# A change to a kernel

A Trainium2 kernel in raw Bass. Each change is traced through the code before it is run; then its result is given, and at the end why.

## The inputs

From the reference program:

~~~python
kernel_name = 'mk_perceiver_d2_seqx_r8_890e76'
~~~

The reference program's inputs, by name, type and shape:

~~~text
x: float32 [32, 64, 256]
ctx_512: float32 [32, 1601, 64]
L0_xattn_Wq: float32 [2048, 256]
L0_xattn_w_kc_q: float32 [16, 128, 192]
L0_xattn_w_kc_kv: float32 [16, 128, 64]
L0_xattn_W_qr: float32 [16, 192, 64]
L0_xattn_W_kr: float32 [16, 64, 64]
L0_xattn_Wo: float32 [256, 2048]
L0_attn_w_qkv: float32 [768, 256]
L0_attn_b_qkv: float32 [768]
L0_attn_w_out: float32 [256, 256]
L0_attn_b_out: float32 [256]
L0_ffn_Wr: float32 [16, 256]
L0_ffn_br: float32 [16]
L0_ffn_W1: float32 [1024, 256]
L0_ffn_W2: float32 [256, 1024]
L1_xattn_Wq: float32 [256, 256]
L1_xattn_Wkv_expand: float32 [512, 64]
L1_xattn_Wout: float32 [256, 256]
L1_attn_Wq: float32 [256, 2048]
L1_attn_bq: float32 [2048]
L1_attn_Wk: float32 [256, 128]
L1_attn_bk: float32 [128]
L1_attn_Wv: float32 [256, 128]
L1_attn_bv: float32 [128]
L1_attn_Wo: float32 [2048, 256]
L1_attn_bo: float32 [256]
L1_ffn_Wr: float32 [256, 8]
L1_ffn_We: float32 [8, 256, 256]
L1_ffn_be: float32 [8, 256]
~~~

## The kernel

This version passes the check below. Parts that the changes do not touch are left out, as marked.

~~~python
from contextlib import ExitStack
import concourse.bass as bass
from concourse import mybir
ALU = mybir.AluOpType
ACT = mybir.ActivationFunctionType
AX = mybir.AxisListType
F32 = mybir.dt.float32
F16 = mybir.dt.float16
I32 = mybir.dt.int32
P = 128
B, S, D = 32, 64, 256
L, DC = 1601, 64
H = 16
TOK = B * S
NT = TOK // P
KT = -(-L // P)
KEYS = KT * P
FULL_P = L // KT
QC = H * S
HH = H // 2
UNITS = 2 * KT
CH = 416
NCH = KEYS // CH
QT = QC // P
MAXES = QT * NCH
MR = 3
RING = 7
GT = 4
NG = NT // GT
GTOK = GT * P
EPS = 1e-5
FIRST_U = (6, 7)
LAST_U = 22
TURN_U = (2, 3)
SUMS_U, SPREAD_U, OUT_U = 8, 11, 15
SLOTS = [[(u, place) for u in range(FIRST_U[j], LAST_U + 1) for place in range(2) if place == 0 or u % 2 == 1] for j in range(2)]
def chunks_in(j, u, place):
    return [n for n in range(MAXES) if SLOTS[j][n * len(SLOTS[j]) // MAXES] == (u, place)]
class Steps:
    def __init__(self, engine, sem, base=0):
        self.engine, self.sem, self.base, self.n = engine, sem, base, 0
    def then(self, instruction, passed=None):
        instruction.then_inc(self.sem, 1)
        self.n += 1
        self.engine.wait_ge(self.sem, self.base + self.n)
        if passed:
            self.engine.sem_inc(passed, 1)
LN_STEPS = 14
def layernorm_rows(dve, steps, x_tiles, out_tiles, stats, mv, half_var, root, work, passed=None):
    n = len(x_tiles)
    for t in range(n - 1):
# ... lines 52 to 68 left out
def part_one(nc, a, x_res, ident, own, own_in):
    with ExitStack() as ctx:
        def sb(name, shape, dt=F32):
            return ctx.enter_context(nc.sbuf_tensor(name, shape, dt))
        def sem(name):
            return ctx.enter_context(nc.semaphore(name))
# ... lines 75 to 81 left out
        q_shift = [sb(f"q_shift{j}", [P, H, S], F16) for j in range(2)]
# ... lines 83 to 87 left out
        def load(sp, b, j):
            src = a["ctx"][bass.ds(b, 1), :, :].rearrange("a l d -> (a l) d")
            sp.dma_start(raw[j][0:FULL_P, :, :], src[0:FULL_P * KT, :].rearrange("(p t) d -> p t d", t=KT)).then_inc(keys_in[j], 16)
            sp.dma_start(raw[j][FULL_P:P, :, :], src[L - (P - FULL_P) * KT:L, :].rearrange("(p t) d -> p t d", t=KT)).then_inc(keys_in[j], 16)
        def load_ahead(sp):
            sp.dma_start(cos[:, :, :], a["cos"]).then_inc(consts_in, 16)
            sp.dma_start(sin[:, :, :], a["sin"]).then_inc(consts_in, 16)
            sp.dma_start(ident16[:, :], a["ident16"]).then_inc(consts_in, 16)
            sp.dma_start(pick[:, :, :], a["pick"]).then_inc(consts_in, 16)
            sp.dma_start(unpick[:, :, :], a["unpick"]).then_inc(consts_in, 16)
            for j in range(2):
                sp.dma_start(k_low[j][DC:P, :], a["k_rows"]).then_inc(consts_in, 16)
                sp.dma_start(q_shift[j][DC:P, :, :], a["q_rows"]).then_inc(consts_in, 16)
            for b in range(2):
                load(sp, b, b)
# ... lines 103 to 115 left out
        held = sb("held", [P, 512])
        inv = sb("inv", [P, P])
        mixed = sb("mixed", [P, HH, 2, S])
        s_bank = [ctx.enter_context(nc.psum_tensor(f"s_bank{k}", [P, 512], F32)) for k in range(2)]
        m_bank = [ctx.enter_context(nc.psum_tensor(f"m_bank{k}", [P, 512], F32)) for k in range(MR)]
        v_bank = ctx.enter_context(nc.psum_tensor("v_bank", [P, 512], F32))
        w_bank = [ctx.enter_context(nc.psum_tensor(f"w_bank{k}", [P, 512], F32)) for k in range(2)]
# ... lines 123 to 125 left out
        query_ready = sem("query_ready")
        query_high = sem("query_high")
        query_low = sem("query_low")
        stacked = sem("stacked")
        turned_ready = sem("turned_ready")
        key_high = sem("key_high")
        key_low = sem("key_low")
        chunk_ready = sem("chunk_ready")
        chunk_max = sem("chunk_max")
        max_steps = sem("max_steps")
        shift_known = sem("shift_known")
        shift_ready = sem("shift_ready")
        shift_placed = sem("shift_placed")
        score_ready = sem("score_ready")
        exp_done = sem("exp_done")
        value_done = sem("value_done")
        held_done = sem("held_done")
        sum_added = sem("sum_added")
        sum_ready = sem("sum_ready")
        inverted = sem("inverted")
        spread_ready = sem("spread_ready")
        doubled = sem("doubled")
        kv_filled = sem("kv_filled")
        norm_done = sem("norm_done")
        out_ready = sem("out_ready")
        x_added = sem("x_added")
        block = ctx.enter_context(nc.Block())
        def walk(engine, first, step):
            first()
            step(0, True, False)
            with engine.Fori(1, NT - 1) as i:
                step(i, False, False)
            step(NT - 1, False, True)
        @block.sync
        def _(sp):
            def step(i, is_first, is_last):
                for j in range(2):
                    if not is_last:
                        sp.wait_ge(rope_done, 2 * i + j + 1)
                        load(sp, 2 * i + j + 2, j)
            load_own(sp, a, own, own_in)
            walk(sp, lambda: None, step)
            sp.wait_ge(own_in, 16 * len(OWN))
        @block.gpsimd
        def _(pool):
            def step(i, is_first, is_last):
                for j in range(2):
                    b = 2 * i + j
                    for k in range(1, KT):
                        pool.wait_ge(exp_done, UNITS * b + 2 * k + 2)
                        if k == 1:
                            if not is_first:
                                pool.wait_ge(sum_ready, b - 1)
                            before = probs[0]
                        else:
                            pool.wait_ge(sum_added, (KT - 1) * b + k - 1)
                            before = sums[j]
                        pool.tensor_tensor(sums[j][:, :, :], before[:, :, :], probs[k % RING][:, :, :], ALU.add).then_inc(sum_added, 1)
            walk(pool, lambda: None, step)
        @block.scalar
        def _(act):
            def query_copy(tile):
                for piece in range(2):
                    act.wait_ge(query_ready, 2 * tile + piece + 1)
                    if not (isinstance(tile, int) and tile == 0):
                        act.wait_ge(stacked, 2 * tile)
                    act.activation(q_hi[:, 4 * piece:4 * piece + 4, :].rearrange("p a t -> p (a t)"), w_bank[piece][:, :], ACT.Copy).then_inc(query_high, 1)
            def key_copy(b, j, n):
                w = min(4 * P, KEYS - 512 * n)
                act.wait_ge(turned_ready, 4 * b + n + 1)
                act.activation(k_high[j][:, 512 * n:512 * n + w], w_bank[n % 2][:, 0:w], ACT.Copy).then_inc(key_high, 1)
            def double(b, j):
                act.wait_ge(rope_done, b + 1)
                act.activation(kv_pair[:, :, 1, :], kv_pair[:, :, 0, :], ACT.Copy).then_inc(doubled, 1)
            def fill_kv(b, j, first_use=False):
                if not first_use:
                    act.wait_ge(value_done, KT * (b - 1))
                act.activation(kv[j][:, :, :], kv_pair[:, :, 0, :], ACT.Copy).then_inc(kv_filled, 1)
            def shift_copy(b, j):
                for c in range(2):
                    act.wait_ge(shift_ready, 2 * b + c + 1)
                    act.activation(q_shift[j][DC:DC + 2, 8 * c:8 * c + 8, :].rearrange("p h s -> p (h s)"), w_bank[c][0:2, :], ACT.Copy).then_inc(shift_placed, 1)
            def first():
                act.wait_ge(consts_in, 16 * 9)
                query_copy(0)
                double(0, 0)
                fill_kv(0, 0, first_use=True)
                for n in range(4):
                    key_copy(0, 0, n)
                shift_copy(0, 0)
            def step(i, is_first, is_last):
                for j in range(2):
                    b = 2 * i + j
                    ahead = not (is_last and j == 1)
                    if ahead:
                        double(b + 1, 1 - j)
                    for u in range(UNITS):
                        k, half = divmod(u, 2)
                        act.wait_ge(score_ready, UNITS * b + u + 1)
                        if half == 0 and not (is_first and j == 0 and k < RING):
                            last = k - RING
                            batch = b
                            if last < 0:
                                last = max(t for t in range(k, KT, RING))
                                batch = b - 1
                            act.wait_ge(value_done, KT * batch + last + 1)
                            act.wait_ge(sum_added, (KT - 1) * batch + max(last, 1))
                        act.activation(probs[k % RING][:, half, :], s_bank[u % 2][:, :], ACT.Exp).then_inc(exp_done, 1)
                        if ahead:
                            if j == 1 and u == 1:
                                query_copy(i + 1)
                            if u == 1:
                                fill_kv(b + 1, 1 - j, first_use=is_first and j == 0)
                            if u == 24:
                                shift_copy(b + 1, 1 - j)
                            if 0 <= u - TURN_U[j] < 4:
                                key_copy(b + 1, 1 - j, u - TURN_U[j])
                    act.wait_ge(value_done, KT * (b + 1))
                    if not (is_first and j == 0):
                        act.wait_ge(norm_done, b)
                    act.activation(held[:, :], v_bank[:, :], ACT.Copy).then_inc(held_done, 1)
            walk(act, first, step)
        @block.vector
        def _(dve):
            def rope(b, j):
                dve.wait_ge(keys_in[j], 32 * ((b - j) // 2 + 1) if isinstance(b, int) else 16 * (b - j) + 32)
                if not (isinstance(b, int) and b == 0):
                    dve.wait_ge(turned_ready, 4 * b)
                    dve.wait_ge(kv_filled, b)
                dve.tensor_tensor(kv_pair[:, :, 0, :], raw[j][:, :, :], cos[:, :, :], ALU.mult).then_inc(rope_products, 1)
                dve.tensor_tensor(turned[:, :, 0:32], raw[j][:, :, 32:64], sin[:, :, 0:32], ALU.mult).then_inc(rope_products, 1)
                dve.tensor_tensor(turned[:, :, 32:64], raw[j][:, :, 0:32], sin[:, :, 32:64], ALU.mult).then_inc(rope_products, 1)
                dve.wait_ge(rope_products, 3 * b + 3)
                dve.tensor_tensor(kv_pair[:, :, 0, :], kv_pair[:, :, 0, :], turned[:, :, :], ALU.add).then_inc(rope_done, 1)
            def query_lows(tile):
                for piece in range(2):
                    dve.wait_ge(query_high, 2 * tile + piece + 1)
                    hi = q_hi[:, 4 * piece:4 * piece + 4, :].rearrange("p a t -> p (a t)")
                    lo = q_lo[:, 4 * piece:4 * piece + 4, :].rearrange("p a t -> p (a t)")
                    dve.tensor_tensor(lo, w_bank[piece][:, :], hi, ALU.subtract).then_inc(query_low, 1)
            def stack(b, j):
                if not (isinstance(b, int) and b < 2):
                    dve.wait_ge(score_ready, UNITS * (b - 1))
                dve.wait_ge(query_low, 2 * (b // 2) + 2 if isinstance(b, int) else b - j + 2)
                for e in range(2):
                    src = slice(DC * e, DC * e + DC)
                    dve.tensor_copy(q_both[j][0:DC, e::2, :], q_hi[src, :, S * j:S * j + S])
                    dve.tensor_copy(q_shift[j][0:DC, e::2, :], q_hi[src, :, S * j:S * j + S])
                    last = dve.tensor_copy(q_both[j][DC:P, e::2, :], q_lo[src, :, S * j:S * j + S])
                last.then_inc(stacked, 1)
            def key_lows(b, j):
                for n in range(4):
                    w = min(4 * P, KEYS - 512 * n)
                    dve.wait_ge(key_high, 4 * b + n + 1)
                    dve.tensor_tensor(k_low[j][0:DC, 512 * n:512 * n + w], w_bank[n % 2][0:DC, 0:w], k_high[j][0:DC, 512 * n:512 * n + w], ALU.subtract).then_inc(key_low, 1)
            def chunk(b, n):
                dve.wait_ge(chunk_ready, MAXES * b + n + 1)
                dve.tensor_reduce(maxes[:, n // NCH, n % NCH:n % NCH + 1], m_bank[n % MR][:, 0:CH], AX.X, ALU.max).then_inc(chunk_max, 1)
            def shift(b):
                dve.wait_ge(chunk_max, MAXES * (b + 1))
                dve.tensor_reduce(neg_max[:, :], maxes[:, :, :], AX.X, ALU.max, negate=True).then_inc(max_steps, 1)
                dve.wait_ge(max_steps, 2 * b + 1)
                dve.tensor_copy(neg_max2[:, :, 0], neg_max[:, :]).then_inc(max_steps, 1)
                dve.wait_ge(max_steps, 2 * b + 2)
                dve.tensor_tensor(neg_max2[:, :, 1], neg_max[:, :], neg_max2[:, :, 0], ALU.subtract).then_inc(shift_known, 1)
            def invert(b):
                dve.wait_ge(sum_ready, b + 1)
                dve.reciprocal(inv[0:QT, :], w_bank[0][0:QT, 0:P]).then_inc(inverted, 1)
            def normalise(b, j, tile):
                dve.wait_ge(spread_ready, b + 1)
                dve.wait_ge(held_done, b + 1)
                if j == 0 and not (isinstance(b, int) and b == 0):
                    dve.wait_ge(out_ready, tile)
                dve.tensor_tensor(mixed[:, :, j, :], held[:, :].rearrange("p (h s) -> p h s", h=HH),
                                  w_bank[1][:, :].rearrange("p (h s) -> p h s", h=HH), ALU.mult).then_inc(norm_done, 1)
            def add_out(tile):
                dve.wait_ge(out_ready, tile + 1)
                xt = x_res[:, bass.ds(tile, 1), :].rearrange("p a d -> p (a d)")
                dve.tensor_tensor(xt, w_bank[0][:, 0:D], xt, ALU.add).then_inc(x_added, 1)
            def first():
                dve.memset(inv[:, :], 0.0).then_inc(const_made, 1)
                dve.wait_ge(consts_in, 16 * 9)
                rope(0, 0)
                query_lows(0)
                stack(0, 0)
                key_lows(0, 0)
                for n in range(MAXES):
                    chunk(0, n)
                shift(0)
                rope(1, 1)
            def step(i, is_first, is_last):
                for j in range(2):
                    b = 2 * i + j
                    ahead = not (is_last and j == 1)
                    behind = not (is_first and j == 0)
                    if ahead:
                        if j == 1:
                            query_lows(i + 1)
                        stack(b + 1, 1 - j)
                        key_lows(b + 1, 1 - j)
                    for u in range(UNITS):
                        if ahead:
                            for n in chunks_in(j, u, 0) + chunks_in(j, u, 1):
                                chunk(b + 1, n)
                        if behind and u == SUMS_U:
                            invert(b - 1)
                        if behind and u == SPREAD_U:
                            normalise(b - 1, 1 - j, i)
                        if u == OUT_U and j == 0 and not is_first:
                            add_out(i - 1)
                    if ahead:
                        shift(b + 1)
                    if not is_last:
                        rope(b + 2, j)
            walk(dve, first, step)
            invert(B - 1)
            normalise(B - 1, 1, NT - 1)
            add_out(NT - 1)
        @block.tensor
        def _(pe):
            def queries(tile, after):
                for piece in range(2):
                    after(piece)
                    for pair in range(4):
                        for c in range(2):
                            h = 8 * piece + 2 * pair
                            last = pe.matmul(w_bank[piece][:, P * pair:P * pair + P],
                                             to_query[:, c, h:h + 2, :].rearrange("p h d -> p (h d)"),
                                             y_cols[:, c, bass.ds(tile * P, P)], start=(c == 0), stop=(c == 1))
                    last.then_inc(query_ready, 1)
            def turn_keys(b, j, n):
                for t in range(4 * n, min(4 * n + 4, KT)):
                    last = pe.transpose(w_bank[n % 2][:, P * (t % 4):P * (t % 4) + P],
                                        kv_pair[:, t, :, :].rearrange("p a d -> p (a d)"), ident[:, :])
                last.then_inc(turned_ready, 1)
            def chunk(b, j, n, first_batch=False):
                if n >= MR:
                    pe.wait_ge(chunk_max, MAXES * b + n - MR + 1)
                elif not first_batch:
                    pe.wait_ge(chunk_max, MAXES * b)
                g, c = divmod(n, NCH)
                pe.matmul(m_bank[n % MR][:, 0:CH], q_both[j][:, 2 * g:2 * g + 2, :].rearrange("p h s -> p (h s)"),
                          k_high[j][:, CH * c:CH * c + CH], start=True, stop=True).then_inc(chunk_ready, 1)
            def shift_rows(b, j):
                pe.wait_ge(shift_known, b + 1)
                for c in range(2):
                    for g in range(4 * c, 4 * c + 4):
                        last = pe.matmul(w_bank[c][0:2, P * (g % 4):P * (g % 4) + P], neg_max2[:, g, :], ident16[:, :], start=True, stop=True)
                    last.then_inc(shift_ready, 1)
            def score(b, j, u):
                t, half = divmod(u, 2)
                keys = slice(P * t, P * t + P)
                cols = slice(8 * half, 8 * half + 8)
                pe.matmul(s_bank[u % 2][:, :], k_high[j][:, keys], q_both[j][:, cols, :].rearrange("p h s -> p (h s)"), start=True, stop=False)
                pe.matmul(s_bank[u % 2][:, :], k_low[j][:, keys], q_shift[j][:, cols, :].rearrange("p h s -> p (h s)"), start=False, stop=True).then_inc(score_ready, 1)
            def values(b, j, t):
                for half in range(2):
                    last = pe.matmul(v_bank[DC * half:DC * half + DC, :], kv[j][:, t, :], probs[t % RING][:, half, :],
                                     start=(t == 0), stop=(t == KT - 1))
                last.then_inc(value_done, 1)
            def add_keys(b, j):
                pe.wait_ge(sum_added, (KT - 1) * (b + 1))
                for g in range(QT):
                    last = pe.matmul(w_bank[0][0:QT, 0:P], pick[:, g, :], sums[j][:, g // 4, P * (g % 4):P * (g % 4) + P], start=(g == 0), stop=(g == QT - 1))
                last.then_inc(sum_ready, 1)
            def spread_inverse(b):
                pe.wait_ge(inverted, b + 1)
                for g in range(QT // 2):
                    last = pe.matmul(w_bank[1][:, P * g:P * g + P], unpick[:, g, :], inv[:, :], start=True, stop=True)
                last.then_inc(spread_ready, 1)
            def project(tile):
                pe.wait_ge(norm_done, 2 * tile + 2)
                for h in range(HH):
                    last = pe.matmul(w_bank[0][:, 0:D], mixed[:, h, :, :].rearrange("p j s -> p (j s)"), to_out[:, h, :], start=(h == 0), stop=(h == HH - 1))
                last.then_inc(out_ready, 1)
            def first():
                pe.wait_ge(consts_in, 16 * 9)
                queries(0, lambda piece: None)
                pe.wait_ge(doubled, 1)
                for n in range(4):
                    if n < 2:
                        pe.wait_ge(query_low, n + 1)
                    else:
                        pe.wait_ge(key_low, n - 1)
                    turn_keys(0, 0, n)
                pe.wait_ge(key_high, 4)
                pe.wait_ge(stacked, 1)
                for n in range(MAXES):
                    chunk(0, 0, n, first_batch=True)
                pe.wait_ge(key_low, 4)
                shift_rows(0, 0)
                pe.wait_ge(const_made, 1)
            def step(i, is_first, is_last):
                for j in range(2):
                    b = 2 * i + j
                    nb = b + 1
                    ahead = not (is_last and j == 1)
                    behind = not (is_first and j == 0)
                    pe.wait_ge(shift_placed, 2 * b + 2)
                    for u in range(UNITS):
                        if not (is_first and j == 0 and u < 2):
                            pe.wait_ge(exp_done, UNITS * b + u - 1)
                        score(b, j, u)
                        if ahead and j == 1 and u == 0:
                            queries(i + 1, lambda piece: None)
                        if ahead and 0 <= u - TURN_U[j] < 4:
                            n = u - TURN_U[j]
                            if n == 0:
                                pe.wait_ge(doubled, nb + 1)
                            if n < 2:
                                if j == 1:
                                    pe.wait_ge(query_low, 2 * (i + 1) + n + 1)
                            else:
                                pe.wait_ge(key_low, 4 * nb + n - 1)
                            turn_keys(nb, 1 - j, n)
                        if ahead:
                            for n in chunks_in(j, u, 0):
# ... lines 443 to 448 left out
                        if u % 2 == 1 and t >= 1:
                            pe.wait_ge(exp_done, UNITS * b + 2 * t)
                            if t == 1:
                                if behind:
                                    pe.wait_ge(held_done, b)
                                pe.wait_ge(kv_filled, b + 1)
                            values(b, j, t - 1)
# ... lines 456 to 458 left out
                            add_keys(b - 1, 1 - j)
                        if behind and u == SPREAD_U:
                            if ahead:
                                pe.wait_ge(key_low, 4 * nb + 4)
                            spread_inverse(b - 1)
                        if ahead:
                            for n in chunks_in(j, u, 1):
                                if n < NCH:
                                    pe.wait_ge(key_high, 4 * nb + (CH * (n + 1) - 1) // 512 + 1)
                                chunk(nb, 1 - j, n)
                        if u == OUT_U and j == 0 and not is_first:
                            project(i - 1)
                        if ahead and u == 24:
                            if j == 0 and not is_first:
                                pe.wait_ge(x_added, i)
                            elif behind:
                                pe.wait_ge(norm_done, b)
                            shift_rows(nb, 1 - j)
                    pe.wait_ge(exp_done, UNITS * (b + 1))
                    values(b, j, KT - 1)
            walk(pe, first, step)
            pe.wait_ge(norm_done, B - 1)
            add_keys(B - 1, 1)
            spread_inverse(B - 1)
            project(NT - 1)
def fold(nc, a, x_res, ident, to_query, to_out, y_cols, load_ahead):
    HG = 8
    with ExitStack() as ctx:
        def sb(name, shape, dt=F32):
            return ctx.enter_context(nc.sbuf_tensor(name, shape, dt))
        def sem(name):
            return ctx.enter_context(nc.semaphore(name))
        wq = sb("wq", [P, H, D])
        wkc = sb("wkc", [96, 2, H, P])
# ... lines 493 to 504 left out
        bank = [ctx.enter_context(nc.psum_tensor(f"fold_bank{k}", [P, 512], F32)) for k in range(8)]
# ... lines 506 to 522 left out
        FB = 4
        @block.sync
        def _(sp):
            def load_x(g):
                tiles = slice(GT * g, GT * g + GT)
                sp.dma_start(x_res[:, tiles, :], a["x"].rearrange("(t p) d -> p t d", p=P)[:, tiles, :]).then_inc(x_in[g], 16)
            sp.dma_start(wqr[:, :, :], a["wqr"]).then_inc(key_weights_in, 16)
            sp.dma_start(wkr[:, :, :], a["wkr"]).then_inc(key_weights_in, 16)
            sp.dma_start(ident[:, :], a["ident"]).then_inc(ident_in, 16)
            load_x(0)
            sp.dma_start(wkc[:, :, :, :], a["wkc"]).then_inc(wkc_in, 16)
            load_x(1)
            sp.dma_start(wq[:, :, :], a["wq"]).then_inc(wq_in, 16)
            load_x(2)
            load_x(3)
            sp.dma_start(wkv[:, :, :], a["wkv"]).then_inc(out_weights_in, 16)
            sp.dma_start(wo[:, :, :], a["wo"]).then_inc(out_weights_in, 16)
            load_ahead(sp)
        @block.tensor
        def _(pe):
            def turn_rows(g):
                pe.wait_ge(rows_ready, g + 1)
                for c in range(2):
                    if g >= 2:
                        pe.wait_ge(cols_copied, 2 * (g - 2) + c + 1)
                    out = bank[FB + (2 * g + c) % 4]
                    for t in range(GT):
                        last = pe.transpose(out[:, P * t:P * t + P], y[:, g, t, P * c:P * c + P], ident[:, :])
                    last.then_inc(cols_ready, 1)
            pe.wait_ge(key_weights_in, 32)
            n = 0
            def begin():
                if n >= FB:
                    pe.wait_ge(job_copied, n - FB + 1)
                return bank[n % FB]
            for c in range(2):
                for g in range(2):
                    out = begin()
                    for h in range(HG):
                        last = pe.matmul(out[0:96, DC * h:DC * h + DC], wqr[:, HG * g + h, 96 * c:96 * c + 96], wkr[:, HG * g + h, :], start=True, stop=True)
                    last.then_inc(job_ready, 1)
                    n += 1
            pe.wait_ge(wkc_in, 16)
            for g in range(2):
                out = begin()
                pe.wait_ge(job_copied, 4)
                for h in range(HG):
                    for c in range(2):
                        last = pe.matmul(out[:, DC * h:DC * h + DC], wkc[:, c, HG * g + h, :], qr_kr[:, c, HG * g + h, :], start=(c == 0), stop=(c == 1))
                last.then_inc(job_ready, 1)
                n += 1
            pe.wait_ge(ident_in, 16)
            turn_rows(0)
            pe.wait_ge(wq_in, 16)
            for c in range(2):
                for g in range(2):
                    out = begin()
                    pe.wait_ge(job_copied, 6)
                    for h in range(HG):
                        last = pe.matmul(out[:, DC * h:DC * h + DC], wq[:, HG * g + h, P * c:P * c + P], kc_kr[:, HG * g + h, :], start=True, stop=True)
                    last.then_inc(job_ready, 1)
                    n += 1
            turn_rows(1)
            turn_rows(2)
            turn_rows(3)
            pe.wait_ge(out_weights_in, 32)
            for g in range(HH // 2):
                out = begin()
                for h in range(2 * g, 2 * g + 2):
                    for half in range(2):
                        last = pe.matmul(out[DC * half:DC * half + DC, D * (h - 2 * g):D * (h - 2 * g) + D],
                                         wkv[:, HH * half + h, :], wo[:, HH * half + h, :], start=True, stop=True)
                last.then_inc(job_ready, 1)
                n += 1
        @block.scalar
        def _(act):
            def job(n):
                act.wait_ge(job_ready, n + 1)
                src = bank[n % FB][0:dests[n].shape[0], :]
                act.activation(dests[n], src.rearrange("p (h d) -> p h d", d=dests[n].shape[-1]), ACT.Copy).then_inc(job_copied, 1)
            def cols(g):
                for c in range(2):
                    act.wait_ge(cols_ready, 2 * g + c + 1)
                    act.activation(y_cols[:, c, GTOK * g:GTOK * g + GTOK], bank[FB + (2 * g + c) % 4][:, :], ACT.Copy).then_inc(cols_copied, 1)
            for n in range(6):
                job(n)
            cols(0)
            for n in range(6, 10):
                job(n)
            for g in range(1, NG):
                cols(g)
            for n in range(10, len(dests)):
                job(n)
        @block.vector
        def _(dve):
            for g in range(NG):
                dve.wait_ge(x_in[g], 16)
                steps = Steps(dve, ln_steps, LN_STEPS * g)
                last = layernorm_rows(dve, steps, [x_res[:, GT * g + t, :] for t in range(GT)], [y[:, g, t, :] for t in range(GT)],
                                      stats, mv, half_var, root, work)
                assert steps.n == LN_STEPS
                last.then_inc(rows_ready, 1)
PARTS = 5
NB0, TOP0 = 16, 4
NE, TOP1 = 8, 2
HF = 1024
HC = HF // P
HD = D // H
HPC = P // HD
PV = 2 * HD + 2
SM = GT * 2
RANK_STEPS = 5
ATT_STEPS = 4
GATE_STEPS = 6
FFN_BANKS = (2, 3, 4, 7)
XV_BANKS = (7, 2, 3, 4)
XR = 3
def rank_below(dve, steps, logits, n, tri, diff, order, rank, keep, top):
    shape = [P, GT, n, n]
    flat = [t.rearrange("p t i j -> p (t i j)") for t in (diff, order)]
    steps.then(dve.tensor_tensor(diff, logits.unsqueeze(2).broadcast_to(shape), logits.unsqueeze(3).broadcast_to(shape), ALU.subtract))
    steps.then(dve.scalar_tensor_tensor(out=order.rearrange("p t i j -> p t (i j)"), in0=diff.rearrange("p t i j -> p t (i j)"), scalar=0.0,
                                        in1=tri.unsqueeze(1).broadcast_to([P, GT, n * n]), op0=ALU.is_equal, op1=ALU.mult))
    steps.then(dve.scalar_tensor_tensor(out=flat[1], in0=flat[0], scalar=0.0, in1=flat[1], op0=ALU.is_gt, op1=ALU.add))
    steps.then(dve.tensor_reduce(rank, order, AX.X, ALU.add))
    steps.then(dve.tensor_scalar(keep, rank, top - 0.5, None, ALU.is_lt))
def part_two(nc, a, out_dram, x_res, ident, own):
    with ExitStack() as ctx:
        def sb(name, shape, dt=F32):
            return ctx.enter_context(nc.sbuf_tensor(name, shape, dt))
        def sem(name):
            return ctx.enter_context(nc.semaphore(name))
# ... lines 655 to 676 left out
        bank = [ctx.enter_context(nc.psum_tensor(f"bank{k}", [P, 512], F32)) for k in range(8)]
# ... lines 678 to 685 left out
        arrived = {name: sem(name) for name in loads}
        def wait_in(engine, name):
            engine.wait_ge(arrived[name], 16 * len(loads[name]))
        def load_weights(sp):
            for name, pairs in loads.items():
                for dst, source in pairs:
                    sp.dma_start(dst, a[source]).then_inc(arrived[name], 16)
        fold_values(nc, bank, own, att_vo, att_row, load_weights)
        y = [sb(f"y2_{r}", [P, GT, D]) for r in range(2)]
# ... lines 695 to 798 left out
        SCALE = [float(D) ** -0.5, 1.0 / P]
        def x_tile(g, t):
            return x_res[:, bass.ds(g * GT + t, 1), :].rearrange("p a d -> p (a d)")
        def x_tiles(g, t, n):
            return x_res[:, bass.ds(g * GT + t, n), :].rearrange("p a d -> p (a d)")
        @block.sync
        def _(sp):
            def load(g):
                sp.dma_start(ctx_first[:, :, :, :], a["ctx_first"][:, bass.ds(g * 2 * GT, 2 * GT), :, :]).then_inc(first_in, 16)
            def step(i, ahead):
                for r in range(2):
                    if ahead or r == 0:
                        sp.wait_ge(xv_ready, 4 * (2 * i + r) + 4)
                        load(2 * i + r + 1)
                for r in range(2):
                    g = 2 * i + r
                    sp.wait_ge(x_new, 2 * PARTS * i + 2 * PARTS - 1 + r)
                    sp.dma_start(out_dram[bass.ds(g * GTOK, GTOK), :].rearrange("(t p) d -> p t d", p=P), x_res[:, bass.ds(g * GT, GT), :]).then_inc(stored, 16)
            sp.dma_start(pair_v[:, :, :, :], a["pair_v"]).then_inc(pair_v_const, 16)
            load(0)
            with sp.Fori(0, NG // 2 - 1) as i:
                step(i, True)
            step(NG // 2 - 1, False)
            sp.wait_ge(stored, 16 * NG)
        @block.gpsimd
        def _(pool):
            with pool.Fori(0, NG // 2) as i:
                def add_row(s, r):
                    pool.wait_ge(rows_ready, 2 * PARTS * i + 6 * s + r + 1)
                    pool.sem_inc(pool_passed, 1)
                    rows = x_res[:, bass.ds((2 * i + r) * GT, GT), :]
                    pool.tensor_tensor(rows, rows, att_row[s][:, :].unsqueeze(1).broadcast_to([P, GT, D]), ALU.add).then_inc(bias_added, 1)
                def cross_attention(g):
                    wait_in(pool, "cross_in")
                    pool.wait_ge(xk1_copied, g + 1)
                    pool.tensor_tensor(wide_k[1][:, :, :, :], xk1[:, :].rearrange("p (b s) -> p b s", s=S).unsqueeze(2).broadcast_to([P, 2 * GT, HPC, S]),
                                       head_mask[:, :].unsqueeze(1).unsqueeze(3).broadcast_to([P, 2 * GT, HPC, S]), ALU.mult).then_inc(wide1_done, 1)
                    for n in range(SM):
                        pool.wait_ge(xs_max, SM * g + n + 1)
                        pool.tensor_tensor(xs[n % XR][:, :, :], xs[n % XR][:, :, :], xmax[:, n % XR, :].unsqueeze(2).broadcast_to([P, HPC, S]), ALU.subtract).then_inc(xs_shifted, 1)
                for r in range(2):
                    add_row(0, r)
                for r in range(2):
                    cross_attention(2 * i + r)
                for r in range(2):
                    add_row(1, r)
        @block.scalar
        def _(act):
            with act.Fori(0, NG // 2) as i:
                def cols(n):
                    for c in range(2):
                        act.wait_ge(cols_ready, 2 * n + c + 1)
                        act.activation(yt[:, c, :], bank[c][:, :], ACT.Copy).then_inc(cols_copied, 1)
                def attention(s, r):
                    n = 4 * i + 2 * s + r
# ... lines 854 to 861 left out
                    act.wait_ge(vals_ready, 2 * n + 1)
                    act.activation(vals[:, 0:2, :].rearrange("p t d -> p (t d)"), bank[6][:, :], ACT.Copy).then_inc(vals_copied, 1)
                    act.wait_ge(att_steps, ATT_STEPS * n + 3)
                    for t in range(GT):
                        last = act.activation(att_p[:, t, :], masked[:, t, :], ACT.Exp, bias=att_shift[:, t:t + 1], scale=SCALE[s], accum_out=att_sum[:, t:t + 1])
                    last.then_inc(att_exp, 1)
                    act.wait_ge(att_turned, n + 1)
                    act.activation(att_pt[:, :], bank[1][:, :], ACT.Copy).then_inc(att_turned_copied, 1)
                def feed_forward(r):
                    g = 2 * i + r
                    cols(2 * PARTS * i + 2 + r)
                    for c in range(HC):
                        act.wait_ge(hidden_ready, HC * g + c + 1)
                        act.activation(hidden[:, c, :], bank[3 + c % 2][:, :], ACT.Gelu).then_inc(gelu_done, 1)
                        if c == HC - 2:
                            act.wait_ge(keep_turned, g + 1)
                            act.activation(keep_t[:, :], bank[7][0:NB0, :], ACT.Copy).then_inc(keep_copied, 1)
                def cross_attention(r):
                    g = 2 * i + r
                    if r == 0:
                        wait_in(act, "cross_in")
                    act.wait_ge(xk_ready, 2 * g + 2)
                    act.activation(xk1[:, :], bank[6][:, :], ACT.Copy).then_inc(xk1_copied, 1)
                    for h in range(HPC):
                        last = act.activation(wide_k[0][:, :, h, :], bank[5][:, :].rearrange("p (b s) -> p b s", s=S), ACT.Copy, scale=head_mask[:, h:h + 1])
                    last.then_inc(wide0_done, 1)
                    cols(2 * PARTS * i + 4 + r)
                    for c in range(2):
                        act.wait_ge(xq_ready, 2 * g + c + 1)
                        act.activation(xq[:, c, :], bank[c][:, :], ACT.Copy).then_inc(xq_copied, 1)
                    for n in range(SM + 2):
                        if n >= 2:
                            act.wait_ge(xpt_ready, SM * g + n - 1)
                            act.activation(xpt[n % 2][:, :, :].rearrange("p a q -> p (a q)"), bank[4 + n % 2][:, :], ACT.Copy).then_inc(xpt_copied, 1)
                        if n < SM:
                            act.wait_ge(xs_shifted, SM * g + n + 1)
                            act.activation(xp[n % 2][:, :], xs[n % XR][:, :, :].rearrange("p h s -> p (h s)"), ACT.Exp, scale=float(HD) ** -0.5).then_inc(xp_done, 1)
                    act.wait_ge(xot_ready, 2 * g + 1)
                    act.activation(xot[:, 0, :], bank[0][:, :], ACT.Copy).then_inc(xot_by_act, 1)
                def mix_experts(r):
                    g = 2 * i + r
                    cols(2 * PARTS * i + 8 + r)
                    act.wait_ge(gate_shifted, g + 1)
                    act.activation(gate[:, :, :], gate[:, :, :], ACT.Exp).then_inc(gate_exp, 1)
                    act.wait_ge(gate_turned, g + 1)
                    act.activation(gate_t[:, :], bank[7][0:NE, :], ACT.Copy).then_inc(gate_copied, 1)
                for r in range(2):
                    attention(0, r)
# ... lines 910 to 921 left out
                def normalised(part, r):
                    n = 2 * PARTS * i + 2 * part + r
                    g = 2 * i + r
                    if part > 0:
                        dve.wait_ge(x_new, n - 1)
                    dve.sem_inc(dve_passed, 1)
                    last = layernorm_rows(dve, Steps(dve, ln_steps, LN_STEPS * n), [x_tile(g, t) for t in range(GT)], [y[r][:, t, :] for t in range(GT)],
                                          stats, mv, half_var, root, work, passed=dve_passed)
                    last.then_inc(rows_ready, 1)
                def normalise_other(part, r):
                    if r == 0:
                        normalised(part, 1)
                    elif part + 1 < PARTS:
                        normalised(part + 1, 0)
# ... lines 936 to 989 left out
                    def finish(t):
                        dve.wait_ge(xo_ready, 2 * GT * g + 2 * t + 2)
                        pv = bank[6 + t % 2][:, 0:HPC * PV].rearrange("p (a v) -> p a v", v=PV)
                        dve.reciprocal(xinv[:, t, :].rearrange("p (a e) -> p a e", e=2), pv[:, :, 2 * HD:PV]).then_inc(xinv_done, 1)
                        dve.wait_ge(xinv_done, GT * g + t + 1)
                        for e in range(2):
                            last = dve.tensor_tensor(xo[:, t, :].rearrange("p (a e d) -> p a e d", e=2, d=HD)[:, :, e, :], pv[:, :, HD * e:HD * e + HD],
                                                     xinv[:, t, e::2].unsqueeze(2).broadcast_to([P, HPC, HD]), ALU.mult)
                        last.then_inc(xo_done, 1)
# ... lines 999 to 1066 left out
        def _(pe):
            with pe.Fori(0, NG // 2) as i:
                def tile(t):
                    return slice(P * t, P * t + P)
                def cols(part, r):
                    n = 2 * PARTS * i + 2 * part + r
                    pe.wait_ge(rows_ready, n + 1)
                    for c in range(2):
                        for t in range(GT):
                            last = pe.transpose(bank[c][:, tile(t)], y[r][:, t, P * c:P * c + P], ident[:, :])
                        last.then_inc(cols_ready, 1)
                    pe.wait_ge(cols_copied, 2 * n + 2)
                    if part + r > 0:
                        pe.wait_ge(x_new, n)
                def attention(s, r):
# ... lines 1082 to 1086 left out
                    for c in range(lins):
                        for k in range(2):
                            last = pe.matmul(bank[2 + c][:, :], att_w[s][:, k, c, :], yt[:, k, :], start=(k == 0), stop=(k == 1))
                        last.then_inc(lin_ready, 1)
                    def values(tiles):
                        for t in tiles:
                            for k in range(2):
                                last = pe.matmul(bank[6 + t // 2][:, D * (t % 2):D * (t % 2) + D], yt[:, k, tile(t)], att_vo[s][:, k, :], start=(k == 0), stop=(k == 1))
                        last.then_inc(vals_ready, 1)
                    values((0, 1))
                    pe.wait_ge(lin_copied, 12 * i + (8 + 2 * r if s else 4 * r) + lins)
                    parts = lins // 2
                    for t in range(GT):
# ... lines 1100 to 1123 left out
                    def hidden_chunk(c):
                        if c >= 2:
                            pe.wait_ge(gelu_done, HC * g + c - 1)
                        for k in range(2):
                            last = pe.matmul(bank[3 + c % 2][:, :], w1[:, k, P * c:P * c + P], yt[:, k, :], start=(k == 0), stop=(k == 1))
                        last.then_inc(hidden_ready, 1)
                    def hidden_out(c):
                        pe.wait_ge(hidden_masked, HC * g + c + 1)
                        for t, k in enumerate(FFN_BANKS):
                            last = pe.matmul(bank[k][:, 0:D], hidden[:, c, tile(t)], w2[:, c, :], start=(c == 0), stop=(c == HC - 1))
                        if c == HC - 1:
                            last.then_inc(ffn_ready, 1)
                    def spread_blocks(c):
                        pe.matmul(bank[5 + c % 2][:, :], spread[:, c, :], keep_t[:, :], start=True, stop=True).then_inc(spread_ready, 1)
# ... lines 1138 to 1251 left out
OWN = {"wv0": [P, 2, D],
# ... lines 1253 to 1256 left out
def load_own(sp, a, own, own_in):
    for name in OWN:
        sp.dma_start(own[name][tuple(slice(None) for _ in OWN[name])], a[name]).then_inc(own_in, 16)
def fold_values(nc, bank, own, att_vo, att_row, load_weights):
    with ExitStack() as ctx:
        def sb(name, shape, dt=F32):
            return ctx.enter_context(nc.sbuf_tensor(name, shape, dt))
        def sem(name):
            return ctx.enter_context(nc.semaphore(name))
# ... lines 1266 to 1273 left out
        def _(sp):
            load_weights(sp)
        @block.tensor
        def _(pe):
            for c in range(2):
                for k in range(2):
                    last = pe.matmul(bank[0][:, D * c:D * c + D], wv0[:, k, P * c:P * c + P], wo0[:, k, :], start=(k == 0), stop=(k == 1))
            last.then_inc(joined, 1)
            for k in range(2):
                last = pe.matmul(bank[1][:, 0:D], bv0[:, k, :], wo0[:, k, :], start=(k == 0), stop=(k == 1))
            last.then_inc(joined, 1)
            pe.wait_ge(heads_summed, 1)
            for c in range(2):
                last = pe.matmul(bank[2][:, D * c:D * c + D], wv1[:, P * c:P * c + P], wo1_sum[:, :], start=True, stop=True)
            last.then_inc(joined, 1)
            pe.matmul(bank[3][:, 0:D], bv1[:, :], wo1_sum[:, :], start=True, stop=True).then_inc(joined, 1)
        @block.scalar
        def _(act):
            for s in range(2):
                act.wait_ge(joined, 2 * s + 1)
                act.activation(att_vo[s][:, :, :].rearrange("p k d -> p (k d)"), bank[2 * s][:, :], ACT.Copy).then_inc(joined_copied, 1)
        @block.vector
        def _(dve):
            dve.tensor_reduce(wo1_sum[:, :], wo1[:, :, :].rearrange("p h d -> p d h"), AX.X, ALU.add).then_inc(heads_summed, 1)
            for s, bo in enumerate((bo0, bo1)):
                dve.wait_ge(joined, 2 * s + 2)
                dve.tensor_tensor(att_row[s][:, :], bank[2 * s + 1][:, 0:D], bo[:, :], ALU.add).then_inc(rows_made, 1)
def bass_perceiver_two_layers(nc, a, out):
    with ExitStack() as ctx:
        x_res = ctx.enter_context(nc.sbuf_tensor("x_res", [P, NT, D], F32))
        ident = ctx.enter_context(nc.sbuf_tensor("ident", [P, P], F32))
        own = {name: ctx.enter_context(nc.sbuf_tensor(name, shape, F32)) for name, shape in OWN.items()}
        own_in = ctx.enter_context(nc.semaphore("own_in"))
        part_one(nc, a, x_res, ident, own, own_in)
        part_two(nc, a, out, x_res, ident, own)
# ... lines 1309 to 1370 left out
def kernel(**inputs):
# ... lines 1372 to 1377 left out
    for name, v in _layouts({k: _np.asarray(v) for k, v in inputs.items()}).items():
        arrays[f"in_{name}"] = v
        args[name] = nc.dram_tensor(f"in_{name}", v.shape, _mybir.dt.from_np(v.dtype), kind="ExternalInput").ap()
    out = nc.dram_tensor("out", (TOK, D), _mybir.dt.float32, kind="ExternalOutput").ap()
# ... lines 1382 to 1385 left out
~~~

## The check

Each version is built for the chip and then run in the instruction-level simulator with its race detector on. The run must end, and the outputs must be finite and agree with the reference within bounds. A version can fail by a data race, a semaphore race, a deadlock, NaN or inf, wrong values, a read of memory that it has not written, or a refusal by the build. The simulator fills memory that was never written with NaN and refuses most reads of bytes that still belong to an earlier tile.

## Change 1, to the kernel above

~~~diff
--- before.py
+++ after.py
@@ -33,6 +33,8 @@
 LAST_U = 22
 TURN_U = (2, 3)
 SUMS_U, SPREAD_U, OUT_U = 8, 11, 15
+SHIFT_U = 24
+SHIFT_BY_DVE = 2
 SLOTS = [[(u, place) for u in range(FIRST_U[j], LAST_U + 1) for place in range(2) if place == 0 or u % 2 == 1] for j in range(2)]
 def chunks_in(j, u, place):
     return [n for n in range(MAXES) if SLOTS[j][n * len(SLOTS[j]) // MAXES] == (u, place)]
@@ -135,7 +137,7 @@
         max_steps = sem("max_steps")
         shift_known = sem("shift_known")
         shift_ready = sem("shift_ready")
-        shift_placed = sem("shift_placed")
+        shift_placed = [sem(f"shift_placed{c}") for c in range(2)]
         score_ready = sem("score_ready")
         exp_done = sem("exp_done")
         value_done = sem("value_done")
@@ -182,6 +184,11 @@
                             before = sums[j]
                         pool.tensor_tensor(sums[j][:, :, :], before[:, :, :], probs[k % RING][:, :, :], ALU.add).then_inc(sum_added, 1)
             walk(pool, lambda: None, step)
+        def shift_copy(engine, b, j, c):
+            engine.wait_ge(shift_ready, 2 * b + c + 1)
+            dst, src = q_shift[j][DC:DC + 2, 8 * c:8 * c + 8, :].rearrange("p h s -> p (h s)"), w_bank[c][0:2, :]
+            op = engine.activation(dst, src, ACT.Copy) if c < 2 - SHIFT_BY_DVE else engine.tensor_copy(dst, src)
+            op.then_inc(shift_placed[c], 1)
         @block.scalar
         def _(act):
             def query_copy(tile):
@@ -201,10 +208,6 @@
                 if not first_use:
                     act.wait_ge(value_done, KT * (b - 1))
                 act.activation(kv[j][:, :, :], kv_pair[:, :, 0, :], ACT.Copy).then_inc(kv_filled, 1)
-            def shift_copy(b, j):
-                for c in range(2):
-                    act.wait_ge(shift_ready, 2 * b + c + 1)
-                    act.activation(q_shift[j][DC:DC + 2, 8 * c:8 * c + 8, :].rearrange("p h s -> p (h s)"), w_bank[c][0:2, :], ACT.Copy).then_inc(shift_placed, 1)
             def first():
                 act.wait_ge(consts_in, 16 * 9)
                 query_copy(0)
@@ -212,7 +215,8 @@
                 fill_kv(0, 0, first_use=True)
                 for n in range(4):
                     key_copy(0, 0, n)
-                shift_copy(0, 0)
+                for c in range(2 - SHIFT_BY_DVE):
+                    shift_copy(act, 0, 0, c)
             def step(i, is_first, is_last):
                 for j in range(2):
                     b = 2 * i + j
@@ -236,8 +240,9 @@
                                 query_copy(i + 1)
                             if u == 1:
                                 fill_kv(b + 1, 1 - j, first_use=is_first and j == 0)
-                            if u == 24:
-                                shift_copy(b + 1, 1 - j)
+                            if u == SHIFT_U:
+                                for c in range(2 - SHIFT_BY_DVE):
+                                    shift_copy(act, b + 1, 1 - j, c)
                             if 0 <= u - TURN_U[j] < 4:
                                 key_copy(b + 1, 1 - j, u - TURN_U[j])
                     act.wait_ge(value_done, KT * (b + 1))
@@ -312,6 +317,8 @@
                 for n in range(MAXES):
                     chunk(0, n)
                 shift(0)
+                for c in range(2 - SHIFT_BY_DVE, 2):
+                    shift_copy(dve, 0, 0, c)
                 rope(1, 1)
             def step(i, is_first, is_last):
                 for j in range(2):
@@ -335,6 +342,8 @@
                             add_out(i - 1)
                     if ahead:
                         shift(b + 1)
+                        for c in range(2 - SHIFT_BY_DVE, 2):
+                            shift_copy(dve, b + 1, 1 - j, c)
                     if not is_last:
                         rope(b + 2, j)
             walk(dve, first, step)
@@ -421,8 +430,9 @@
                     nb = b + 1
                     ahead = not (is_last and j == 1)
                     behind = not (is_first and j == 0)
-                    pe.wait_ge(shift_placed, 2 * b + 2)
                     for u in range(UNITS):
+                        if u < 2:
+                            pe.wait_ge(shift_placed[u], b + 1)
                         if not (is_first and j == 0 and u < 2):
                             pe.wait_ge(exp_done, UNITS * b + u - 1)
                         score(b, j, u)
@@ -468,7 +478,7 @@
                                 chunk(nb, 1 - j, n)
                         if u == OUT_U and j == 0 and not is_first:
                             project(i - 1)
-                        if ahead and u == 24:
+                        if ahead and u == SHIFT_U:
                             if j == 0 and not is_first:
                                 pe.wait_ge(x_added, i)
                             elif behind:
~~~

### Trace

1. The hunks in order.
 - Constants `SHIFT_U = 24` and `SHIFT_BY_DVE = 2`.
 - `shift_placed` becomes two semaphores, one for each `c`.
 - A shared `shift_copy(engine, b, j, c)` reads `w_bank[c][0:2, :]`, writes `q_shift[j][DC:DC+2, 8c:8c+8, :]`, and increments `shift_placed[c]`.
 - ACT's own `shift_copy` goes. Its two calls become loops over `range(2 - SHIFT_BY_DVE)`.
 - DVE gains the copies after `shift(0)` and after `shift(b + 1)`.
 - PE's wait `shift_placed >= 2b+2` before the unit loop becomes `if u < 2: pe.wait_ge(shift_placed[u], b + 1)` inside it.
 - The literal 24 becomes `SHIFT_U` in PE's `shift_rows` condition.

2. Which engine copies? `range(2 - 2)` is empty, so ACT copies nothing. `range(0, 2)` gives c = 0, 1 on DVE. Inside, `c < 0` is false, so `engine.tensor_copy(dst, src)` runs on `dve`, which has that method. The source is fp32 PSUM, partitions 0-1, 512 columns in one bank. The destination is fp16 SBUF, partitions 64-65, 8 x 64 = 512 elements. The Trainium skill's PSUM page lets VectorE read PSUM, and the 4-byte write rule concerns PSUM outputs only. The operands are legal.

3. Counts. Each `shift_placed[c]` gets one increment per batch: batch 0 in `first`, batch b+1 in the step of batch b. Before batch b both end at b+1, which is the value PE waits for. In batch 31 `ahead` is false, so the last copies are for batch 31, made during batch 30. No increment is missing, and only DVE increments each semaphore.

4. Can DVE's new waits close a cycle? In the prologue PE runs its chunks, waits `key_low >= 4`, then `shift_known >= 1`, and increments `shift_ready` twice. DVE's `shift(0)` precedes its copies, so both advance. In the step of batch b, DVE has finished `invert(b-1)`, `normalise(b-1)`, `add_out(i-1)` and all chunks before it waits for `shift_ready >= 2(b+1)+1`. PE at u = 24 needs `x_added >= i` or `norm_done >= b`, both issued earlier on DVE, and `shift_known`, issued just before. ACT's exps through u = 23 need scores, values and pool sums, none of which comes from DVE's later `rope(b + 2, j)`. ACT's `double(b+1)` needs `rope_done >= b+2`, issued one batch earlier. No cycle closes.

5. Does the DVE write to `q_shift` overtake an older reader? For batch b+1 the buffer was last read by the scores of batch b-1. DVE's `stack(b + 1, 1 - j)` waits `score_ready >= UNITS * b`, which is all units of batch b-1, and it precedes the copy. For batches 0 and 1 the only older access is the `q_rows` DMA. `dve.wait_ge(consts_in, 16 * 9)` covers it: 5 loads plus 2 x 2 make 9.

6. Does each score read its shift rows after the write? Unit 0 has half 0 and reads head columns 0..7, which are c = 0, and waits `shift_placed[0]`. Unit 1 reads 8..15 and waits `shift_placed[1]`. Units 2 and up come after both waits on PE. The split fits the scores.

7. The old wait covered more than the scores: it also kept PE from rewriting either `w_bank` before its shift rows were copied. What does PE write to `w_bank` between the u = 0 wait and the u = 1 wait? For j = 0 nothing printed does: `turn_keys` starts at u = 2, `add_keys` comes under the partly omitted condition at u about 8, and chunks start at u = 6 and use `m_bank`. For j = 1 there is `if ahead and j == 1 and u == 0: queries(i + 1, lambda piece: None)`, printed directly after `score(b, j, u)`.

8. Trace of i = 0, j = 1, b = 1.
 - During batch 0, u = 24, PE's `shift_rows(1, 1)` fills `w_bank[0][0:2]` and `w_bank[1][0:2]`, making `shift_ready` 3 and then 4.
 - DVE copies c = 0 (`shift_placed[0]` becomes 2), then c = 1 reads `w_bank[1][0:2, :]` (`shift_placed[1]` becomes 2).
 - PE ends batch 0, then at u = 0 waits `shift_placed[0] >= 2` and `exp_done >= 25`, and issues `score(1, 1, 0)`.
 - PE then calls `queries(1, ...)`. Piece 0 writes `w_bank[0]`, whose copy has been waited for. Piece 1 writes `w_bank[1][:, 0:512]` over all 128 partitions, rows 0-1 included.
 - The wait `shift_placed[1] >= 2` comes only at u = 1, after that write.

9. Does anything else order DVE's c = 1 read before the piece 1 write? `after(piece)` is `lambda piece: None`, so `queries` holds no wait. After `shift_rows(1, 1)` PE waits on `exp_done` for the remaining units, from ACT. ACT no longer performs the copy and waits for nothing that follows it on DVE. The `shift_placed[0]` increment belongs to the instruction before c = 1, so it says nothing about c = 1 having finished. `chunk_max` was issued earlier on DVE, and in this trip PE waits for neither `norm_done` nor `x_added` before `queries`. The omitted lines after `for n in chunks_in(j, u, 0):` stand after the `queries` call, so they cannot help this trip. The read and the write are unordered, on the same bytes of the same bank. The Trainium skill's PSUM page also calls a TensorE write against a VectorE read in one bank and quadrant a collision.

10. Does it recur, and does something fail sooner? A middle trip, i = 7, b = 15: PE waits `shift_placed[0] >= 16`, then writes `w_bank[1]` with `shift_placed[1] >= 16` still unwaited. At i = 15, j = 1 `ahead` is false and `queries` is not called. In the prologue, `queries(0)` precedes any shift rows, and batch 0 runs j = 0, where step 7 found no early write. So the first unprotected access is in batch 1. Later writers of both banks (`turn_keys` at u >= 2) follow both waits.

11. Weighing. Counts, operand legality, score reads and progress all hold. The narrowed wait drops the protection of `w_bank[1]` against `queries` at j = 1, u = 0. Timing may let the copy finish first, since a score and eight matmuls stand between, but no semaphore says so, and the race detector is on. The forecast is a data race on `w_bank[1]` between DVE's `tensor_copy` for c = 1 and PE's query matmuls of piece 1.

Verdict before the run: it fails with a data race (chance of passing: 5 in 100).

### Result

The version failed with a data race.

~~~text
PsumBankConflict: PSUM bank conflict (core 0): PE WRITE(w_bank1) and the earlier DVE READ(w_bank1) both use PSUM bank 7, partitions 0-31, and nothing orders them: the earlier instruction is DVE instruction #205 and engine PE is only synchronized with DVE instructions through #204.
Prior Instruction I-1884 : DVE TensorCopy wait:S[shift_ready]>=4 out=[dt.float16@q_shift1_set+66048:[[1024, 2], [1, 512]]] in=[dt.float32@w_bank1_set:[[512, 2], [1, 512]]]  update:S[shift_placed1]++1
Current Instruction I-2875 :  PE Matmult out=[dt.float32@w_bank1_set:[[512, 128], [1, 128]]] in=[dt.float32@y_cols_set+128:[[4096, 128], [1, 128]], dt.float32@to_query_set+512:[[2048, 128], [1, 128]]] start_tensor_calc=True stop_tensor_calc=False tile_size=(128, 128) tile_position=(0, 0) 
Prior Instruction Traceback:
  File
~~~

## Trying a fix

Steps 7 to 9 found this fault. DVE #205 is the c = 1 copy, `shift_ready` >= 4; #204 is the c = 0 copy, all that `shift_placed[0]` proves to PE. The Matmult is piece 1 of `queries` on `w_bank[1]`. Each piece needs its own wait.

~~~diff
--- before.py
+++ after.py
@@ -438,5 +438,5 @@
                         score(b, j, u)
                         if ahead and j == 1 and u == 0:
-                            queries(i + 1, lambda piece: None)
+                            queries(i + 1, lambda piece: pe.wait_ge(shift_placed[piece], b + 1))
                         if ahead and 0 <= u - TURN_U[j] < 4:
                             n = u - TURN_U[j]
~~~

Piece 1 now follows `shift_placed[1] >= b + 1`, so the c = 1 read ends before its bank is rewritten. Both copies for batch b are already ahead of anything DVE needs from these queries, so no cycle appears. Increments are unchanged, and the next one follows PE's later `shift_rows`, hence the wait. The other printed writers come at u >= 2, after both waits. The remaining risk is an order that ACT's copies gave in a left-out line. Chance of passing: 93 in 100.

The patched version passed the check.

The pass confirms that no deadlock or second race stood behind this one in the simulator; the patched version was not run on a chip. The patch cures the fault: piece 1 waits for the c = 1 copy itself. Both copies stay on DVE. The wait for piece 0 repeats one already taken at u = 0, and the later wait at u = 1 is now redundant at j = 1 wherever `queries` runs. "#204 is the c = 0 copy" is inferred from DVE's order; the message names no such instruction.

## Why change 1 failed

The deciding rule is in the code and the message: a PE write must be ordered, by a wait or a chain of waits, after another engine's earlier read of the same bank and 32-partition quadrant. Before the change `pe.wait_ge(shift_placed, 2 * b + 2)` stood ahead of the whole unit loop and covered both copies.

A run on the chip can go wrong too: the Trainium skill's PSUM page says a TensorE write meeting a VectorE read in one bank and quadrant raises `PSUM_COLLISION`, and readers mostly get wrong data. Whether the two overlap in time on a chip was not tried.

The trace in hindsight. Steps 7 to 9 decided it.

Step 9 is false in "waits for nothing that follows it on DVE". ACT's `double(2)` at the start of batch 1 waits `rope_done >= 3`, incremented by `rope(2, 0)`, which DVE issues after the copies. It does not help: the most that PE has waited for by then is `exp_done >= 26`, at the end of batch 0, met by batch 0's exp at u = 25, ahead of that wait. The reason given for "they cannot help this trip" is also incomplete: those of the left-out lines that are outside the chunk loop run at u = 25 of batch 0 too, between `shift_rows(1, 1)` and `queries`, where a wait could have ordered the pair.

Step 7's `add_keys` "at u about 8" rests on left-out lines; nothing depends on it. The failing run settled that no unseen line ordered the pair. It did not test step 4's progress argument to the end; the patched version ran to the end with DVE's copies in place, which bears that argument out.

To carry over. When one wait for several copies is split into per-bank waits moved later, list, for each bank, every write to it between the old wait's place and that bank's new wait, since the old wait may also have guarded the bank's next writer (here the query matmuls) and not only the reader it was named for.
